# A change to a kernel

A Trainium2 kernel in raw Bass. Each change is traced through the code before it is run; then its result is given, and at the end why.

## The inputs

From the reference program:

~~~python
kernel_name = 'mk_cond_seq_d2_seqx_r4_3ef755'
~~~

The reference program's inputs, by name, type and shape:

~~~text
x: float32 [16, 256, 256]
itok_B_6_14: int32 [16]
itok_B_34_63: int32 [16]
fside_Bx16xSxS_0: float32 [16, 16, 256, 256]
mask_Bx1xSxS_bk0: bool [16, 1, 256, 256]
L0_cond_ln_g: float32 [256]
L0_cond_ln_b: float32 [256]
L0_cond_subj_emb: float32 [32, 64]
L0_cond_hyp_w1: float32 [64, 128]
L0_cond_hyp_b1: float32 [128]
L0_cond_hyp_w2: float32 [128, 128]
L0_cond_hyp_b2: float32 [128]
L0_cond_sty_w1: float32 [128, 64]
L0_cond_sty_b1: float32 [64]
L0_cond_sty_w2: float32 [64, 512]
L0_cond_sty_b2: float32 [512]
L0_cond_router_w: float32 [256, 8]
L0_cond_exp_w1: float32 [8, 256, 1024]
L0_cond_exp_b1: float32 [8, 1024]
L0_cond_exp_w2: float32 [8, 1024, 256]
L0_cond_exp_b2: float32 [8, 256]
L1_cond_W_ada: float32 [256, 512]
L1_cond_b_ada: float32 [512]
L1_cond_Wq: float32 [256, 256]
L1_cond_bq: float32 [256]
L1_cond_Wk: float32 [256, 256]
L1_cond_bk: float32 [256]
L1_cond_Wv: float32 [256, 256]
L1_cond_bv: float32 [256]
L1_cond_Wo: float32 [256, 256]
L1_cond_bo: float32 [256]
L1_cond_W1: float32 [256, 1024]
L1_cond_b1: float32 [1024]
L1_cond_W2: float32 [1024, 256]
L1_cond_b2: float32 [256]
L1_cond_g2: float32 [256]
L1_cond_beta2: float32 [256]
~~~

## The kernel

This version passes the check below. Parts that the changes do not touch are left out, as marked.

~~~python
from contextlib import ExitStack
import numpy as np
import concourse.bass as bass
from concourse import mybir
F32 = mybir.dt.float32
F32R = mybir.dt.float32r
I32 = mybir.dt.int32
U32 = mybir.dt.uint32
U8 = mybir.dt.uint8
ALU = mybir.AluOpType
ACT = mybir.ActivationFunctionType
X = mybir.AxisListType.X
P = 128
B, T, D = 16, 256, 256
J = T // P
C = D // P
E, FF = 8, 1024
F = FF // P
K = 2
H, HD = 16, 16
SUBJ, SE, SH = 32, 64, 128
REGION = B * T + P
TILES = (K * B * T - P) // P + E
MAGIC = 8388608.0
MASKED = -3.0e38
LN_G, LN_B, HYP_B1, HYP_B2, STY_B1, STY_B2 = 0, 2, 4, 5, 6, 7
ADA_B, Q_B, K_B, FF_B1, LN2_G, LN2_B = 11, 15, 17, 19, 27, 29
FREQ, PART, VECS = 31, 32, 33
IDENT, BELOW, ONES, SLOT, TILE_NO, REGION_ROW, SPREAD, CONSTS = 0, 128, 256, 384, 392, 464, 472, 728
class Steps:
    def __init__(self, eng, sem, base=0):
        self.eng, self.sem, self.at = eng, sem, base
    def did(self, instruction):
        self.at = self.at + 1
# ... lines 35 to 41 left out
def wait_alone(eng, sem, value):
    if isinstance(value, int):
        eng.wait_ge(sem, value)
    else:
        value = eng.to_reg(value)
        eng.wait_ge(sem, 1)
        eng.wait_ge(sem, value)
def wait_free(eng, sem, value, alone=False):
    if isinstance(value, int):
        if value > 0:
            eng.wait_ge(sem, value)
    elif alone:
        wait_alone(eng, sem, value)
    else:
        eng.wait_ge(sem, value)
def exists(n):
    return not isinstance(n, int) or 0 <= n < B
def neighbour(n, h, ahead):
    h = h + ahead
    return (n + h // H if h // H else n), h % H
def entries(eng, step):
    for n in range(-2, 3):
        step(n, n % 2)
# ... lines 65 to 71 stand in the diff
def condition_and_route(nc, ctx, io, keep):
    sems = {}
    def sem(name):
        if name not in sems:
            sems[name] = ctx.enter_context(nc.semaphore(name))
        return sems[name]
    def sb(name, shape, dt=F32):
        return ctx.enter_context(nc.sbuf_tensor(name, shape, dt))
    def bank(name):
        return ctx.enter_context(nc.psum_tensor(name, [P, 512], F32))
    const, vec = keep["const"], keep["vec"]
    ident = const[:, IDENT:IDENT + P]
# ... lines 84 to 88 left out
    w1 = sb("w1", [P, E, C * FF])
    w2 = sb("w2", [P, E, F * D])
# ... lines 91 to 106 left out
    hT, h2T = [columns[:, i, :].rearrange("p (c t) -> p c t", c=C) for i in range(2)]
# ... lines 108 to 138 left out
    htokT = {n: sb(f"htokT_{n}", [P, C, P], F32R) for n in ("hi", "lo")}
    hidT = {n: sb(f"hidT_{n}", [P, FF], F32R) for n in ("hi", "lo")}
    w1_part = {n: sb(f"w1_{n}", [P, PARTS, 512], F32R) for n in ("hi", "lo")}
    w2_part = {n: sb(f"w2_{n}", [P, PARTS, 512], F32R) for n in ("hi", "lo")}
    b1 = [sb(f"b1_row{i}", [P, FF]) for i in range(2)]
    b2 = [sb(f"b2_row{i}", [P, D]) for i in range(2)]
# ... lines 145 to 181 left out
        for par in range(2):
# ... lines 183 to 197 left out
            row = io["b2"][bass.ds(expert_of(tile.t), 1), :].rearrange("e n -> (e n)")
# ... lines 199 to 261 left out
                    pool.tensor_tensor(w2_part["lo"][:, k, :], w2_piece(e, k), w2_part["hi"][:, k, :].bitcast(F32),
                                       ALU.subtract).then_inc(sem("w2_split"), 1)
# ... lines 264 to 296 left out
            act.activation(htokT["hi"][:], ps_t[:, 0:C * P].rearrange("p (c m) -> p c m", c=C), ACT.Copy).then_inc(sem("htokT_upper"), 1)
# ... lines 298 to 301 left out
                act.activation(hidT["hi"][:, i * 512:(i + 1) * 512], ps_th[i][:, :], ACT.Relu).then_inc(sem("hidT_upper"), 1)
# ... lines 303 to 306 left out
                act.activation(w1_part["hi"][:, k, :], w1_piece(e, k), ACT.Copy).then_inc(sem("w1_upper"), 1)
# ... lines 308 to 311 left out
                act.activation(w2_part["hi"][:, k, :], w2_piece(e, k), ACT.Copy).then_inc(sem("w2_upper"), 1)
# ... lines 313 to 325 left out
    def _(pe):
# ... lines 327 to 361 left out
        def turn_in(tile):
            t = tile.t
            pe.wait_ge(sem(f"tile_in{tile.par}"), 16 * (tile.before + 1))
            if isinstance(t, int) and t == 0:
# ... lines 366 to 368 left out
                pe.wait_ge(sem("htokT_split"), t)
# ... lines 370 to 376 stand in the diff
                i, c = k // C, k % C
# ... lines 378 to 384 stand in the diff
        def turn_hidden(t):
            pe.wait_ge(sem("hid_ready"), 2 * (t + 1))
            wait_free(pe, sem("hidT_split"), 2 * t)
            for f in range(F):
                last = pe.transpose(ps_th[f // 4][:, (f % 4) * P:(f % 4 + 1) * P], hid[:, f * P:(f + 1) * P], ident)
            last.then_inc(sem("hid_turned"), 1)
        def down(t):
            pe.wait_ge(sem("hidT_split"), 2 * (t + 1))
            wait_free(pe, sem("y_ready"), t)
# ... lines 394 to 400 stand in the diff
        def body(tile):
# ... lines 402 to 412 left out
    def _(dve):
        xn = keep["xn"]
        dve.wait_ge(consts_in, consts_need)
        cond_vector(nc, dve, cond, vec, ps_h0, ps_h1, gamma, beta, keep, sem)
# ... lines 417 to 553 left out
                dve.scalar_tensor_tensor(hidT["lo"][:, cols], ps_th[i][:, :], 0.0, hidT["hi"][:, cols].bitcast(F32),
                                         ALU.max, ALU.subtract).then_inc(sem("hidT_split"), 1)
# ... lines 556 to 565 left out
            dve.tensor_tensor(w1_part["lo"][:, k, :], w1_piece(e, k), w1_part["hi"][:, k, :].bitcast(F32),
                              ALU.subtract).then_inc(sem("w1_split"), 1)
        def lower_tokens(t):
            dve.wait_ge(sem("htokT_upper"), t + 1)
            dve.tensor_tensor(htokT["lo"][:], ps_t[:, 0:C * P].rearrange("p (c m) -> p c m", c=C), htokT["hi"][:].bitcast(F32),
                              ALU.subtract).then_inc(sem("htokT_split"), 1)
# ... lines 572 to 577 left out
        def body(tile):
# ... lines 579 to 593 left out
                lower_w1(t + 1, e, 3)
# ... lines 595 to 600 stand in the diff
    def __init__(self, round_, offset):
        self.round, self.offset = round_, offset
        self.t = UNROLL * round_ + offset
        self.par = offset % 2
        self.before = UNROLL // 2 * round_ + offset // 2
# ... lines 606 to 653 left out
        last = pe.matmul(ps_a[:, m * B:(m + 1) * B], w["sty_w2"][:, m * P:(m + 1) * P], w["a3"][:, :], start=True, stop=True)
# ... lines 655 to 670 left out
def cond_vector(nc, dve, w, vec, ps_a, ps_b, gamma, beta, keep, sem):
# ... lines 672 to 684 left out
        last = dve.tensor_scalar(w["angle"][:, i, :], w["q"][:], vec[:, FREQ:FREQ + 1], None, ALU.mult)
    s.then(last)
    for i in range(2):
        last = dve.tensor_scalar(w["turns"][:, i, :], w["angle"][:, i, :], 1.0 / (2 * np.pi), 0.25 * i, ALU.mult, ALU.add)
# ... lines 689 to 706 left out
        last = dve.tensor_scalar(beta[:, c, :], ps_a[:, (C + c) * B:(C + c + 1) * B], vec[:, STY_B2 + C + c:STY_B2 + C + c + 1], None, ALU.add)
    s.then(last)
    s.then(dve.tensor_scalar(w["neg"][:], w["pre"][:], -1.0, None, ALU.mult))
    dve.tensor_tensor(w["low"][:], w["pre"][:], w["neg"][:], ALU.min).then_inc(sem("low_ready"), 1)
# ... lines 711 to 714 left out
    s.then(dve.tensor_scalar(w["half"][:], w["half"][:], 1.0, 0.5, ALU.add, ALU.mult))
    dve.tensor_tensor(w["wave"][:], w["half"][:], w["turns"][:], ALU.mult).then_inc(sem("wave_ready"), 1)
    dve.wait_ge(sem("cond_product"), 6)
    for c in range(C):
        dve.tensor_scalar(keep["scale"][:, c, :], ps_b[:, c * B:(c + 1) * B], vec[:, ADA_B + c:ADA_B + c + 1], 1.0, ALU.add, ALU.add)
# ... lines 720 to 727 stand in the diff
    sems = {}
    def sem(name):
        if name not in sems:
            sems[name] = ctx.enter_context(nc.semaphore(name))
        return sems[name]
    def sb(name, shape, dt=F32):
        return ctx.enter_context(nc.sbuf_tensor(name, shape, dt))
    def bank(name):
        return ctx.enter_context(nc.psum_tensor(name, [P, 512], F32))
    const, vec, gates, out_row = keep["const"], keep["vec"], keep["gates"], keep["out_row"]
    scale, shift, xn = keep["scale"], keep["shift"], keep["xn"]
    ident = const[:, IDENT:IDENT + P]
    x_rows = io["x"].rearrange("(b j p) d -> b p j d", j=J, p=P)
    out_rows = io["out"].rearrange("(b j p) d -> b p j d", j=J, p=P)
# ... lines 742 to 748 stand in the diff
    minus_half = sb("minus_half2", [P, J])
    row_now = sb("row_now", [P, K * J], U32)
    gate_now = sb("gate_now", [P, K * J])
    mod_now = sb("mod_now", [P, 2, C])
    x = sb("x", [P, J, D])
    picked_rows = sb("picked_rows", [P, K * J, D])
    src = sb("src", [P, J, D])
    stats, mv, rstd = sb("stats", [P, J, 6]), sb("mv", [P, J, 2]), sb("rstd", [P, J])
    xmT = [sb(f"xmT{i}", [P, C, T]) for i in range(2)]
    part = {n: sb(n, [P, C, T], F32R) for n in ("q_hi", "q_lo", "k_hi", "k_lo")}
    q_stack = [sb(f"q_stack{i}", [P, H // 2, T]) for i in range(2)]
    k_stack = [sb(f"k_stack{i}", [P, H // 2, T]) for i in range(2)]
    V_WIDE = (P // HD) * (P + HD)
# ... lines 762 to 773 stand in the diff
    ctx_raw = sb("ctx_raw", [P, C, T])
    ctxT = sb("ctxT", [P, C, T])
    x3 = sb("x3", [P, J, D])
# ... lines 777 to 791 stand in the diff
    @block.sync
    def _(sp):
        def load_x(n):
            wait_free(sp, sem("src_read"), n, alone=True)
            sp.dma_start(x[:], x_rows[bass.ds(n, 1)].rearrange("b p j d -> p (b j) d")).then_inc(sem("x2_in"), 16)
        def load_mask(n):
# ... lines 798 to 807 stand in the diff
                sp.wait_ge(sem(f"{which}_split"), 2 * C * (n + 1))
                for piece in ("hi", "lo"):
                    name = f"{which}_{piece}"
                    sp.dma_start(io[name].rearrange("(m p) t -> p m t", p=P), part[name][:].bitcast(F32)).then_inc(sem("split_sent"), 16)
            sp.wait_ge(sem("split_sent"), 64 * (n + 1))
            if n_int_or(n) >= 2:
                sp.wait_ge(sem("scores_done"), H * (n - 1))
            for which, dst, order in (("q", q_stack[par], ("hi", "lo", "hi", "lo")), ("k", k_stack[par], ("hi", "hi", "lo", "lo"))):
                for term, piece in enumerate(order):
                    rows = io[f"{which}_{piece}"].rearrange("(s i d) t -> i d s t", i=2, d=HD)
                    for i in range(2):
# ... lines 819 to 835 stand in the diff
    def _(pool):
# ... lines 837 to 841 left out
        def gather(n):
            wait_free(pool, sem("src_read"), n)
            wait_free(pool, sem("xmT_ready"), C * n)
            pool.tensor_copy(gate_now[:], gates[:, bass.ds(n, 1), :, :].rearrange("p b k j -> p (b k j)")).then_inc(sem("entry_cols"), 1)
            pool.tensor_copy(mod_now[:, 0, :], scale[:, :, bass.ds(n, 1)].rearrange("p c b -> p (c b)")).then_inc(sem("entry_cols"), 1)
            pool.tensor_copy(mod_now[:, 1, :], shift[:, :, bass.ds(n, 1)].rearrange("p c b -> p (c b)")).then_inc(sem("entry_cols"), 1)
            pool.tensor_copy(row_now[:], out_row[:, bass.ds(n, 1), :].rearrange("p b q -> p (b q)")).then_inc(sem("entry_cols"), 1)
            wait_alone(pool, sem("entry_cols"), 4 * (n + 1))
            for q in range(K * J):
                pool.indirect_dma_start(picked_rows[:, q, :], None, io["expert_out"],
# ... lines 852 to 860 stand in the diff
            wait_alone(pool, sem("mask_in"), 16 * (n + 1))
# ... lines 862 to 881 stand in the diff
        entries(pool, step)
    @block.scalar
    def _(act):
        for dst, name in ((wq, "wq"), (wk, "wk"), (wv, "wv")):
            act.dma_start(dst[:], io[name]).then_inc(sem("qkv_in"), 16)
# ... lines 887 to 910 stand in the diff
            wait_free(act, sem("split_sent"), 64 * n)
            for m in range(C):
                act.activation(part[f"{which}_hi"][:, m, :], ps_g[g][:, m * T:(m + 1) * T], ACT.Identity,
                               bias=shift_by[:, m:m + 1]).then_inc(sem(f"{which}_split"), 1)
        def take_ctx(n, g):
            act.wait_ge(sem("pv_done"), H * n + (g + 1) * (H // 2))
            wait_free(act, sem("ctxT_ready"), n)
# ... lines 918 to 934 stand in the diff
                if exists(ahead):
                    exponentials(ahead, head, par if head else 1 - par)
                if exists(n) and by_scalar(h):
                    take_probT(n, h)
                if h == 0 and exists(n - 1):
# ... lines 940 to 955 stand in the diff
        entries(act, step)
    @block.tensor
    def _(pe):
        def scores(n, h, par):
            if h == 0:
                wait_alone(pe, sem("stack_in"), 256 * (n + 1))
            wait_free(pe, sem("neg_ready"), J * (H * n + h - 1), alone=True)
            rows = slice((h % 2) * 64, (h % 2) * 64 + 64)
            for j in range(J):
                last = pe.matmul(ps_s[h % 2][:, j * T:(j + 1) * T], q_stack[par][rows, h // 2, j * P:(j + 1) * P].bitcast(F32R),
                                 k_stack[par][rows, h // 2, :].bitcast(F32R), start=True, stop=True)
            last.then_inc(sem("scores_done"), 1)
        def turn_probs(n, h):
            pe.wait_ge(sem("p_ready"), J * (H * n + h + 1))
            before, head = neighbour(n, h, -2)
            if exists(before):
# ... lines 972 to 978 stand in the diff
            g, i = h // (H // 2), h % (H // 2)
            if h == 0:
                pe.wait_ge(sem("v_ready"), J * (n + 1))
# ... lines 982 to 988 stand in the diff
            if by_scalar(h):
                eng.wait_ge(sem("pT_scalar"), 12 * n + h - h // 4 + 1)
            else:
# ... lines 992 to 1006 stand in the diff
            pe.wait_ge(sem("xn2_ready"), J * (n + 1))
# ... lines 1008 to 1020 stand in the diff
            last.then_inc(sem("wo_done"), 1)
        def query_or_key(n, par, which, w, g):
            if which == "q":
                pe.wait_ge(sem("xmT_ready"), C * (n + 1))
            else:
                wait_free(pe, sem("x3_ready"), n - 1)
            for m in range(C):
                for c in range(C):
                    last = pe.matmul(ps_g[g][:, m * T:(m + 1) * T], w[:, c, m * P:(m + 1) * P], xmT[par][:, c, :],
                                     start=(c == 0), stop=(c == C - 1))
            last.then_inc(sem(f"{which}_done"), 1)
        def values(n, par):
# ... lines 1033 to 1039 stand in the diff
            pe.wait_ge(sem("h_rows_ready"), J * (n + 1))
            if exists(n + 2):
# ... lines 1042 to 1068 stand in the diff
            for h in range(H):
                ahead, head = neighbour(n, h, 2)
                if exists(ahead):
                    scores(ahead, head, par if head >= 2 else 1 - par)
                if exists(n):
                    turn_probs(n, h)
                if isinstance(n, int) and n == 1 and h == 0:
                    pe.wait_ge(sem("setup_done"), 2)
# ... lines 1077 to 1082 left out
                        output(n - 1, 1 - par)
                if exists(n + 1):
# ... lines 1085 to 1093 stand in the diff
                    if h == 6:
# ... lines 1095 to 1102 stand in the diff
        pe.wait_ge(sem("setup_done"), 1)
        entries(pe, step)
    @block.vector
    def _(dve):
# ... lines 1107 to 1111 left out
            dve.wait_ge(sem("rows_in"), 16 * K * J * (n + 1))
# ... lines 1113 to 1132 left out
        def normalise(n):
            dve.wait_ge(sem("rstd_ready"), n + 1)
            for j in range(J):
                dve.tensor_scalar(xn[:, j, :], src[:, j, :], mv[:, j, 0:1], rstd[:, j:j + 1],
                                  ALU.subtract, ALU.mult).then_inc(sem("xn2_ready"), 1)
        def minimum(n, h, par):
            wait_alone(dve, sem("scores_done"), H * n + h + 1)
            if h % CHUNK == 0:
                wait_alone(dve, sem("bias_masked"), PIECES * n + h // CHUNK + 1)
# ... lines 1142 to 1153 stand in the diff
            wait_free(dve, sem("inv_turned"), n)
            s.did(dve.tensor_scalar(undefined[:], neg_max[par][:], 1e10, 0.0, ALU.mult, ALU.mult))
            s.then(dve.reciprocal(inv[:].rearrange("p j h -> p h j"), total[par][:]))
            dve.tensor_tensor(inv[:], inv[:], undefined[:].rearrange("p h j -> p j h"), ALU.add).then_inc(sem("inv_ready"), 1)
# ... lines 1158 to 1169 stand in the diff
                dve.scalar_tensor_tensor(part[f"{which}_lo"][:, m, :], ps_g[g][:, m * T:(m + 1) * T], shift_by[:, m:m + 1],
                                         part[f"{which}_hi"][:, m, :].bitcast(F32), ALU.add, ALU.subtract).then_inc(sem(f"{which}_split"), 1)
        def take_values(n, par):
            dve.wait_ge(sem("v_done"), n + 1)
            if n_int_or(n) >= 2:
# ... lines 1175 to 1186 stand in the diff
            for j in range(J):
                last = dve.bn_stats(stats2[:, j, :], x3[:, j, :])
            s.then_alone(last)
            wait_free(dve, sem("rstd2_ready"), n, alone=True)
            for j in range(J):
                last = dve.bn_aggr(mv2[:, j, :], stats2[:, j, :])
# ... lines 1193 to 1223 stand in the diff
            dve.tensor_scalar(wq[:], wq[:], 1.0 / 4, None, ALU.mult)
# ... lines 1225 to 1232 stand in the diff
                prepare_attention()
            for h in range(H):
                ahead, head = neighbour(n, h, 1)
                if exists(ahead):
# ... lines 1237 to 1242 stand in the diff
                    if h == 1:
# ... lines 1244 to 1246 left out
                    if h == 4:
# ... lines 1248 to 1269 stand in the diff
                        combine_first(n + 2)
                    if h == 13:
                        combine_second(n + 2)
                    if h == 14:
# ... lines 1274 to 1279 stand in the diff
def n_int_or(n):
    return n if isinstance(n, int) else B
def layers(nc, io):
    with ExitStack() as ctx:
        keep = {
            "const": ctx.enter_context(nc.sbuf_tensor("const", [P, CONSTS], F32)),
            "vec": ctx.enter_context(nc.sbuf_tensor("vec", [P, VECS], F32)),
            "gates": ctx.enter_context(nc.sbuf_tensor("gates", [P, B, K, J], F32)),
            "out_row": ctx.enter_context(nc.sbuf_tensor("out_row", [P, B, K * J], U32)),
            "scale": ctx.enter_context(nc.sbuf_tensor("scale", [P, C, B], F32)),
            "shift": ctx.enter_context(nc.sbuf_tensor("shift", [P, C, B], F32)),
            "xn": ctx.enter_context(nc.sbuf_tensor("xn", [P, J, D], F32)),
            "consts_in": ctx.enter_context(nc.semaphore("consts_in")),
        }
        io["dispatch"] = nc.dram_tensor("dispatch", (E * REGION, D), F32, kind="Internal").ap()
        io["expert_out"] = nc.dram_tensor("expert_out", (TILES * P, D), F32, kind="Internal").ap()
        for name in ("q_hi", "q_lo", "k_hi", "k_lo"):
            io[name] = nc.dram_tensor(name + "_rows", (D, T), F32, kind="Internal").ap()
# ... lines 1298 to 1301 left out
def kernel(**inputs):
# ... lines 1303 to 1314 left out
    const = np.zeros((P, CONSTS), np.float32)
# ... lines 1316 to 1322 left out
    vec = np.concatenate([columns(first(n)) for n in ("ln_g", "ln_b", "hyp_b1", "hyp_b2", "sty_b1", "sty_b2")]
# ... lines 1324 to 1344 left out
    io = {k: nc.dram_tensor(k + "_dram", v.shape, mybir.dt.from_np(v.dtype), kind="ExternalInput").ap() for k, v in arrays.items()}
    io["out"] = nc.dram_tensor("out_dram", (B * T, D), F32, kind="ExternalOutput").ap()
    layers(nc, io)
    result = run_bass_kernel_spmd(nc, [{k + "_dram": v for k, v in arrays.items()}], core_ids=[0])
    return result.results[0]["out_dram"].reshape(B, T, D)
~~~

## The check

Each version is built for the chip and then run in the instruction-level simulator with its race detector on. The run must end, and the outputs must be finite and agree with the reference within bounds. A version can fail by a data race, a semaphore race, a deadlock, NaN or inf, wrong values, a read of memory that it has not written, or a refusal by the build. The simulator fills memory that was never written with NaN and refuses most reads of bytes that still belong to an earlier tile.

## Change 1, to the kernel above

~~~diff
--- before.py
+++ after.py
@@ -65,7 +65,7 @@
     with eng.Fori(1, B // 2 - 2) as i:
         step(2 * i + 1, 1)
         step(2 * i + 2, 0)
-    for n in range(B - 3, B + 1):
+    for n in range(B - 3, B + 2):
         step(n, n % 2)
 def spread(ap, shape, at):
     return ap.unsqueeze(at).to_broadcast(shape)
@@ -370,7 +370,6 @@
             for c in range(C):
                 last = pe.transpose(ps_t[:, c * P:(c + 1) * P], htok[tile.par][:, c * P:(c + 1) * P], ident)
             last.then_inc(sem("tile_turned"), 1)
-        passes = (("hi", "hi"), ("hi", "lo"), ("lo", "hi"))
         def up(t):
             pe.wait_ge(sem("htokT_split"), t + 1)
             for k in range(PARTS):
@@ -378,7 +377,7 @@
                 pe.wait_ge(sem("w1_split"), PARTS * t + k + 1)
                 if c == 0:
                     wait_free(pe, sem("hid_ready"), 2 * t + i - 1)
-                for n, (a, b) in enumerate(passes):
+                for n, (a, b) in enumerate(PASSES):
                     last = pe.matmul(ps_h[i][:, :], htokT[a][:, c, :], w1_part[b][:, k, :],
                                      start=(c == 0 and n == 0), stop=(c == C - 1 and n == 2))
                 last.then_inc(sem("w1_used"), 1)
@@ -394,7 +393,7 @@
             for k in range(PARTS):
                 pe.wait_ge(sem("w2_split"), PARTS * t + k + 1)
                 for f in (2 * k, 2 * k + 1):
-                    for n, (a, b) in enumerate(passes):
+                    for n, (a, b) in enumerate(PASSES):
                         last = pe.matmul(ps_y[:, 0:D], hidT[a][:, f * P:(f + 1) * P], w2_part[b][:, k, (f % 2) * D:(f % 2 + 1) * D],
                                          start=(f == 0 and n == 0), stop=(f == F - 1 and n == 2))
                 last.then_inc(sem("w2_used"), 1)
@@ -595,6 +594,7 @@
             if a_tile(t - 1):
                 take_out(tile.ahead(-1))
         tile_loop(dve, body)
+PASSES = (("hi", "hi"), ("hi", "lo"), ("lo", "hi"))
 PARTS = 4
 UNROLL = 4
 class Tile:
@@ -720,8 +720,9 @@
         last = dve.tensor_scalar(keep["shift"][:, c, :], ps_b[:, (C + c) * B:(C + c + 1) * B],
                                  vec[:, ADA_B + C + c:ADA_B + C + c + 1], None, ALU.add)
     s.then(last)
-CHUNK = 4
+CHUNK = 2
 PIECES = H // CHUNK
+RING = PIECES // 2
 def by_scalar(h):
     return h % 4 != 3
 def transformer(nc, ctx, io, keep):
@@ -742,7 +743,8 @@
     bias_rows = io["bias"].rearrange("b h (j p) k -> b p h j k", p=P)
     mask_rows = io["mask"].rearrange("b (j p) k -> b p j k", p=P)
     wq, wk, wv, wo = [sb(n, [P, C, D]) for n in ("wq", "wk", "wv", "wo")]
-    w1, w2 = sb("ff1", [P, C, FF]), sb("ff2", [P, F, D])
+    w1 = {n: sb(f"ff1_{n}", [P, C, FF], F32R) for n in ("hi", "lo")}
+    w2 = {n: sb(f"ff2_{n}", [P, F, D], F32R) for n in ("hi", "lo")}
     bv, bo, b2 = [sb(n, [P, D]) for n in ("bv", "bo", "b2")]
     q_b = sb("q_b", [P, C])
     tanh_b = sb("tanh_b", [P, F])
@@ -762,12 +764,12 @@
     v_pad = [sb(f"v_pad{i}", [P, J, C, V_WIDE]) for i in range(2)]
     mask = sb("mask", [P, J, T // 4], U32)
     mask_f = sb("mask_f", [P, J, T])
-    bias = sb("bias", [P, PIECES, CHUNK, J * T])
+    bias = sb("bias", [P, RING, CHUNK, J * T])
     neg = [sb(f"neg{i}", [P, J, T]) for i in range(2)]
     neg_max = [sb(f"neg_max{i}", [P, H, J]) for i in range(2)]
     total = [sb(f"total{i}", [P, H, J]) for i in range(2)]
-    prob = [sb(f"prob{i}", [P, J, T]) for i in range(4)]
-    probT = [sb(f"probT{i}", [P, J, T]) for i in range(4)]
+    prob = [sb(f"prob{i}", [P, J, T]) for i in range(2)]
+    probT = [sb(f"probT{i}", [P, J, T]) for i in range(2)]
     undefined = sb("undefined", [P, H, J])
     inv = sb("inv", [P, J, H])
     invT = sb("invT", [H, T])
@@ -777,15 +779,18 @@
     x3b = sb("x3b", [P, J, D])
     stats2, mv2, rstd2 = sb("stats2", [P, J, 6]), sb("mv2", [P, J, 2]), sb("rstd2", [P, J])
     h_rows = sb("h_rows", [P, J, D])
-    hT = sb("hT", [P, C, T])
+    hT = h_rows[:]
+    hT_part = {n: sb(f"hT_{n}", [P, C, T], F32R) for n in ("hi", "lo")}
     tanh_f = sb("tanh_f", [P, 4, T])
     up_f = sb("up_f", [P, 4, T])
-    act_f = sb("act_f", [P, F, T])
-    result = sb("result", [P, J, D])
+    act_part = {n: sb(f"act_{n}", [P, F, T], F32R) for n in ("hi", "lo")}
+    result = x3b
     ps_s = [bank(f"ps_s{i}") for i in range(2)]
     ps_p = [bank(f"ps_p{i}") for i in range(2)]
     ps_ctx = [bank(f"ps_ctx{i}") for i in range(2)]
     ps_g = [bank(f"ps_g{i}") for i in range(2)]
+    w1_raw = [buf[:].rearrange("p f t -> p (f t)") for buf in (up_f, tanh_f)]
+    w2_raw = [buf[:].rearrange("p j d -> p (j d)") for buf in (ctx_raw, x3, x3b, h_rows)]
     def halves(ap):
         return ap.rearrange("p (i n) -> p i n", i=2)
     block = ctx.enter_context(nc.Block())
@@ -798,10 +803,10 @@
             wait_free(sp, sem("mask_taken"), n, alone=True)
             sp.dma_start(mask[:], mask_rows[bass.ds(n, 1)].rearrange("b p j k -> p (b j) k")).then_inc(sem("mask_in"), 16)
         def load_bias(n, c):
-            wait_free(sp, sem("neg_ready"), J * (H * (n - 1) + CHUNK * (c + 1)), alone=True)
-            sp.dma_start(bias[:, c, :, :].rearrange("p h (j k) -> p h j k", j=J),
+            wait_free(sp, sem("neg_ready"), J * (H * n + CHUNK * (c - RING + 1)), alone=True)
+            sp.dma_start(bias[:, c % RING, :, :].rearrange("p h (j k) -> p h j k", j=J),
                          bias_rows[bass.ds(n, 1), :, c * CHUNK:(c + 1) * CHUNK].rearrange("b p h j k -> p (b h) j k")
-                         ).then_inc(sem(f"bias_in{c}"), 16)
+                         ).then_inc(sem(f"bias_in{c % RING}"), 16)
         def stack(n, par):
             wait_free(sp, sem("stack_in"), 16 * 16 * n, alone=True)
             for which in ("q", "k"):
@@ -819,17 +824,28 @@
                         at = i * 64 + term * HD
                         sp.dma_start(dst[at:at + HD, :, :], rows[i]).then_inc(sem("stack_in"), 16)
         def step(n, par):
+            starting = isinstance(n, int) and n < 0
             if exists(n + 2):
                 load_x(n + 2)
+            if exists(n):
+                load_bias(n, RING)
+                load_bias(n, RING + 1)
+            if exists(n - 2):
+                sp.wait_ge(sem("result_ready"), n - 1)
+                sp.dma_start(out_rows[bass.ds(n - 2, 1)].rearrange("b p j d -> p (b j) d"), result[:]).then_inc(sem("out_sent"), 16)
             if exists(n + 1):
-                load_bias(n + 1, 0)
                 load_mask(n + 1)
+                if starting:
+                    load_bias(n + 1, 0)
+            if exists(n):
+                load_bias(n, RING + 2)
+            if exists(n + 1):
                 stack(n + 1, 1 - par)
-                for c in range(1, PIECES):
+            if exists(n):
+                load_bias(n, RING + 3)
+            if exists(n + 1):
+                for c in range(1 if starting else 0, RING):
                     load_bias(n + 1, c)
-            if exists(n - 1):
-                sp.wait_ge(sem("result_ready"), n)
-                sp.dma_start(out_rows[bass.ds(n - 1, 1)].rearrange("b p j d -> p (b j) d"), result[:]).then_inc(sem("out_sent"), 16)
         entries(sp, step)
         sp.wait_ge(sem("out_sent"), 16 * B)
     @block.gpsimd
@@ -852,9 +868,9 @@
                                         bass.IndirectOffsetOnAxis(ap=row_now[:, q:q + 1], axis=0),
                                         bounds_check=TILES * P - 1, oob_is_err=False).then_inc(sem("rows_in"), 16)
         def add_mask(n, c):
-            pool.wait_ge(sem(f"bias_in{c}"), 16 * (n + 1))
+            wait_alone(pool, sem(f"bias_in{c % RING}"), 16 * (2 * n + c // RING + 1))
             pool.wait_ge(sem("mask_taken"), n + 1)
-            pool.tensor_tensor(bias[:, c, :, :], bias[:, c, :, :],
+            pool.tensor_tensor(bias[:, c % RING, :, :], bias[:, c % RING, :, :],
                                spread(mask_f[:].rearrange("p j k -> p (j k)"), [P, CHUNK, J * T], 1), ALU.add
                                ).then_inc(sem("bias_masked"), 1)
         def take_mask(n):
@@ -862,20 +878,26 @@
             wait_free(pool, sem("bias_masked"), PIECES * n, alone=True)
             pool.tensor_scalar(mask_f[:], mask[:].bitcast(U8), MASKED, None, ALU.mult).then_inc(sem("mask_taken"), 1)
         def step(n, par):
+            starting = isinstance(n, int) and n < 0
+            if exists(n):
+                add_mask(n, RING - 1)
+                add_mask(n, RING)
             if exists(n - 1):
                 rsqrt(rstd2, mv2, "var2_ready", "rstd2_ready", n - 1)
             if exists(n):
-                add_mask(n, PIECES - 1)
+                add_mask(n, RING + 1)
             if exists(n + 2):
                 gather(n + 2)
-            starting = isinstance(n, int) and n < 0
+            if exists(n):
+                add_mask(n, RING + 2)
+                add_mask(n, RING + 3)
             if exists(n + 1):
                 take_mask(n + 1)
                 add_mask(n + 1, 0)
             if exists(n + 2) and starting:
                 rsqrt(rstd, mv, "var_ready", "rstd_ready", n + 2)
             if exists(n + 1):
-                for c in range(1, PIECES - 1):
+                for c in range(1, RING - 1):
                     add_mask(n + 1, c)
             if exists(n + 2) and not starting:
                 rsqrt(rstd, mv, "var_ready", "rstd_ready", n + 2)
@@ -887,24 +909,27 @@
         act.wait_ge(sem("rows_in"), 16 * K * J)
         for i, dst in enumerate((bv, bo, b2)):
             act.dma_start(dst[:], io["rows"][i].partition_broadcast(P)).then_inc(sem("layer_in"), 16)
-        for dst, name in ((wo, "wo"), (w1, "ff_w1"), (w2, "ff_w2")):
-            act.dma_start(dst[:], io[name]).then_inc(sem("layer_in"), 16)
+        act.dma_start(wo[:], io["wo"]).then_inc(sem("layer_in"), 16)
+        for c, dst in enumerate(w1_raw):
+            act.dma_start(dst, io["ff_w1"][:, c, :]).then_inc(sem("layer_in"), 16)
+        for i, dst in enumerate(w2_raw):
+            act.dma_start(dst, io["ff_w2"][:, 2 * i:2 * i + 2, :].rearrange("p f d -> p (f d)")).then_inc(sem("layer_in"), 16)
         def exponentials(n, h, par):
             act.wait_ge(sem("neg_ready"), J * (H * n + h + 1))
-            wait_free(act, sem("p_turned"), H * n + h - 3)
-            for j in range(J):
-                act.activation(prob[h % 4][:, j, :], neg[h % 2][:, j, :], ACT.Exp, scale=-1.0,
+            wait_free(act, sem("p_turned"), H * n + h - 1)
+            for j in range(J):
+                act.activation(prob[h % 2][:, j, :], neg[h % 2][:, j, :], ACT.Exp, scale=-1.0,
                                bias=neg_max[par][:, h, j:j + 1], accum_out=total[par][:, h, j:j + 1]).then_inc(sem("p_ready"), 1)
         def take_probT(n, h):
             act.wait_ge(sem("p_turned"), H * n + h + 1)
-            wait_free(act, sem("pv_done"), H * n + h - 3)
-            act.activation(probT[h % 4][:], halves(ps_p[h % 2][:, :]), ACT.Copy).then_inc(sem("pT_scalar"), 1)
+            wait_free(act, sem("pv_done"), H * n + h - 1)
+            act.activation(probT[h % 2][:], halves(ps_p[h % 2][:, :]), ACT.Copy).then_inc(sem("pT_scalar"), 1)
         def modulate(n, par):
             act.wait_ge(sem("xnT2_done"), n + 1)
             act.wait_ge(sem("entry_cols"), 4 * (n + 1))
             wait_free(act, sem("wo_done"), n - 1)
             for c in range(C):
-                act.activation(xmT[par][:, c, :], ps_g[0][:, c * T:(c + 1) * T], ACT.Identity, bias=mod_now[:, 1, c:c + 1],
+                act.activation(xmT[par][:, c, :], ps_g[1][:, c * T:(c + 1) * T], ACT.Identity, bias=mod_now[:, 1, c:c + 1],
                                scale=mod_now[:, 0, c:c + 1]).then_inc(sem("xmT_ready"), 1)
         def upper(n, which, g, shift_by):
             act.wait_ge(sem(f"{which}_done"), n + 1)
@@ -918,17 +943,22 @@
             act.activation(ctx_raw[:, g, :], ps_ctx[g][:, 0:T], ACT.Copy).then_inc(sem("ctx_taken"), 1)
         def take_hT(n):
             act.wait_ge(sem("h_turned"), n + 1)
-            wait_free(act, sem("ff1_done"), 4 * n)
+            wait_free(act, sem("hT_split"), n)
             for c in range(C):
-                act.activation(hT[:, c, :], ps_g[1][:, c * T:(c + 1) * T], ACT.Identity, bias=vec[:, LN2_B + c:LN2_B + c + 1],
+                act.activation(hT[:, c, :], ps_g[0][:, c * T:(c + 1) * T], ACT.Identity, bias=vec[:, LN2_B + c:LN2_B + c + 1],
                                scale=vec[:, LN2_G + c:LN2_G + c + 1]).then_inc(sem("hT2_ready"), 1)
         def tanh(n, pair):
             act.wait_ge(sem("ff1_done"), 4 * n + pair + 1)
-            wait_free(act, sem("act_ready"), F * n + 2 * (pair - 1))
+            wait_free(act, sem("gelu_ready"), 4 * n + pair - 1)
             for i in range(2):
                 f = 2 * pair + i
-                act.activation(tanh_f[:, f % 4, :], ps_g[pair % 2][:, i * T:(i + 1) * T], ACT.Tanh, bias=tanh_b[:, f:f + 1],
+                act.activation(tanh_f[:, f % 4, :], ps_g[1 - pair % 2][:, i * T:(i + 1) * T], ACT.Tanh, bias=tanh_b[:, f:f + 1],
                                scale=0.851).then_inc(sem("tanh2_ready"), 1)
+        def upper_gelu(n, pair):
+            act.wait_ge(sem("gelu_ready"), 4 * n + pair + 1)
+            wait_free(act, sem("ff2_done"), n)
+            at = 2 * pair % 4
+            act.activation(act_part["hi"][:, 2 * pair:2 * pair + 2, :], up_f[:, at:at + 2, :], ACT.Copy).then_inc(sem("act_upper"), 1)
         def step(n, par):
             for h in range(H):
                 ahead, head = neighbour(n, h, 1)
@@ -940,16 +970,20 @@
                     take_ctx(n - 1, 1)
                 if h == 8 and exists(n):
                     take_ctx(n, 0)
+                if isinstance(n, int) and n == 0 and h == 8:
+                    act.wait_ge(sem("setup_done"), 2)
                 if exists(n + 1):
                     if h == 2:
                         modulate(n + 1, 1 - par)
                     if h == 4:
-                        upper(n + 1, "q", 0, q_b)
+                        upper(n + 1, "q", 1, q_b)
                     if h == 5:
-                        upper(n + 1, "k", 1, vec[:, K_B:K_B + C])
+                        upper(n + 1, "k", 0, vec[:, K_B:K_B + C])
                 if exists(n - 1):
                     if h == 6:
                         take_hT(n - 1)
+                    if 9 <= h < 13:
+                        upper_gelu(n - 1, h - 9)
                     if 7 <= h < 11:
                         tanh(n - 1, h - 7)
         act.wait_ge(sem("setup_done"), 1)
@@ -972,7 +1006,7 @@
                 wait_probT(pe, before, head)
             for kt in range(J):
                 for j in range(J):
-                    last = pe.transpose(ps_p[h % 2][:, kt * T + j * P:kt * T + (j + 1) * P], prob[h % 4][:, j, kt * P:(kt + 1) * P], ident)
+                    last = pe.transpose(ps_p[h % 2][:, kt * T + j * P:kt * T + (j + 1) * P], prob[h % 2][:, j, kt * P:(kt + 1) * P], ident)
             last.then_inc(sem("p_turned"), 1)
         def weigh(n, h, par):
             wait_probT(pe, n, h)
@@ -982,7 +1016,7 @@
             if i == 0:
                 wait_free(pe, sem("ctx_taken"), C * n + g - 1)
             for kt in range(J):
-                last = pe.matmul(ps_ctx[g][:, 0:T], v_pad[par][:, kt, g, i * P:(i + 1) * P], probT[h % 4][:, kt, :],
+                last = pe.matmul(ps_ctx[g][:, 0:T], v_pad[par][:, kt, g, i * P:(i + 1) * P], probT[h % 2][:, kt, :],
                                  start=(i == 0 and kt == 0), stop=(i == H // 2 - 1 and kt == J - 1))
             last.then_inc(sem("pv_done"), 1)
         def wait_probT(eng, n, h):
@@ -992,15 +1026,15 @@
                 eng.wait_ge(sem("pT_vector"), 4 * n + h // 4 + 1)
         def turn_inv(n):
             pe.wait_ge(sem("inv_ready"), n + 1)
-            wait_free(pe, sem("result_ready"), n)
-            for j in range(J):
-                last = pe.transpose(ps_g[0][0:H, j * P:(j + 1) * P], inv[:, j, :], ident)
+            wait_free(pe, sem("gelu_ready"), 4 * n)
+            for j in range(J):
+                last = pe.transpose(ps_g[1][0:H, j * P:(j + 1) * P], inv[:, j, :], ident)
             last.then_inc(sem("inv_turned"), 1)
         def spread_inv(n):
             wait_alone(pe, sem("invT_ready"), n + 1)
-            wait_free(pe, sem("act_ready"), F * n, alone=True)
+            wait_free(pe, sem("result_ready"), n, alone=True)
             for m in range(C):
-                last = pe.matmul(ps_g[1][:, m * T:(m + 1) * T], const[0:H, SPREAD + m * P:SPREAD + (m + 1) * P], invT[:, :],
+                last = pe.matmul(ps_g[0][:, m * T:(m + 1) * T], const[0:H, SPREAD + m * P:SPREAD + (m + 1) * P], invT[:, :],
                                  start=True, stop=True)
             last.then_inc(sem("inv_spread"), 1)
         def turn_x(n):
@@ -1008,13 +1042,13 @@
             wait_free(pe, sem("invT_ready"), n - 1)
             for c in range(C):
                 for j in range(J):
-                    last = pe.transpose(ps_g[0][:, c * T + j * P:c * T + (j + 1) * P], xn[:, j, c * P:(c + 1) * P], ident)
+                    last = pe.transpose(ps_g[1][:, c * T + j * P:c * T + (j + 1) * P], xn[:, j, c * P:(c + 1) * P], ident)
             last.then_inc(sem("xnT2_done"), 1)
         def output(n, par):
             pe.wait_ge(sem("ctxT_ready"), n + 1)
             for j in range(J):
                 for m in range(C):
-                    sums = ps_g[1][:, j * D + m * P:j * D + (m + 1) * P]
+                    sums = ps_g[0][:, j * D + m * P:j * D + (m + 1) * P]
                     for c in range(C):
                         pe.matmul(sums, ctxT[:, c, j * P:(j + 1) * P], wo[:, c, m * P:(m + 1) * P], start=(c == 0), stop=False)
                     last = pe.matmul(sums, xmT[par][:, m, j * P:(j + 1) * P], ident, start=False, stop=True)
@@ -1033,7 +1067,7 @@
             pe.wait_ge(sem("q_split"), 2 * C * (n + 1))
             for kt in range(J):
                 for c in range(C):
-                    last = pe.matmul(ps_g[0][:, kt * D:(kt + 1) * D], xmT[par][:, c, kt * P:(kt + 1) * P], wv[:, c, :],
+                    last = pe.matmul(ps_g[1][:, kt * D:(kt + 1) * D], xmT[par][:, c, kt * P:(kt + 1) * P], wv[:, c, :],
                                      start=(c == 0), stop=(c == C - 1))
             last.then_inc(sem("v_done"), 1)
         def turn_h(n):
@@ -1042,27 +1076,30 @@
                 pe.wait_ge(sem("k_split"), 2 * C * (n + 3))
             for c in range(C):
                 for j in range(J):
-                    last = pe.transpose(ps_g[1][:, c * T + j * P:c * T + (j + 1) * P], h_rows[:, j, c * P:(c + 1) * P], ident)
+                    last = pe.transpose(ps_g[0][:, c * T + j * P:c * T + (j + 1) * P], h_rows[:, j, c * P:(c + 1) * P], ident)
             last.then_inc(sem("h_turned"), 1)
         def feed_up(n, pair):
             if pair == 0:
-                pe.wait_ge(sem("hT2_ready"), C * (n + 1))
+                pe.wait_ge(sem("hT_split"), n + 1)
                 if exists(n + 2):
                     pe.wait_ge(sem("v_ready"), J * (n + 3))
             elif pair >= 2:
-                pe.wait_ge(sem("act_ready"), F * n + 2 * (pair - 1))
+                pe.wait_ge(sem("gelu_ready"), 4 * n + pair - 1)
             for i in range(2):
                 f = 2 * pair + i
                 for c in range(C):
-                    last = pe.matmul(ps_g[pair % 2][:, i * T:(i + 1) * T], w1[:, c, f * P:(f + 1) * P], hT[:, c, :],
-                                     start=(c == 0), stop=(c == C - 1))
+                    for k, (a, b) in enumerate(PASSES):
+                        last = pe.matmul(ps_g[1 - pair % 2][:, i * T:(i + 1) * T], w1[a][:, c, f * P:(f + 1) * P], hT_part[b][:, c, :],
+                                         start=(c == 0 and k == 0), stop=(c == C - 1 and k == 2))
             last.then_inc(sem("ff1_done"), 1)
         def feed_down(n, quarter):
             j, half = quarter // 2, quarter % 2
-            pe.wait_ge(sem("act_ready"), F * n + (F if quarter else F // 2 + 2))
+            pe.wait_ge(sem("gelu_ready"), 4 * n + 4)
+            pe.wait_ge(sem("act_split"), 4 * n + (4 if quarter else 2))
             for f in range(4 * half, 4 * half + 4):
-                last = pe.matmul(ps_g[0][:, j * D:(j + 1) * D], act_f[:, f, j * P:(j + 1) * P], w2[:, f, :],
-                                 start=(f == 0), stop=(f == F - 1))
+                for k, (a, b) in enumerate(PASSES):
+                    last = pe.matmul(ps_g[0][:, j * D:(j + 1) * D], act_part[a][:, f, j * P:(j + 1) * P], w2[b][:, f, :],
+                                     start=(f == 0 and k == 0), stop=(f == F - 1 and k == 2))
             if quarter == 3:
                 last.then_inc(sem("ff2_done"), 1)
         def step(n, par):
@@ -1085,9 +1122,9 @@
                     if h == 2:
                         turn_x(n + 1)
                     if h == 4:
-                        query_or_key(n + 1, 1 - par, "q", wq, 0)
+                        query_or_key(n + 1, 1 - par, "q", wq, 1)
                     if h == 5:
-                        query_or_key(n + 1, 1 - par, "k", wk, 1)
+                        query_or_key(n + 1, 1 - par, "k", wk, 0)
                     if h == 6:
                         values(n + 1, 1 - par)
                 if exists(n - 1):
@@ -1095,8 +1132,8 @@
                         turn_h(n - 1)
                     if 7 <= h < 11:
                         feed_up(n - 1, h - 7)
-                    if 11 <= h < 15:
-                        feed_down(n - 1, h - 11)
+                    if h >= 12:
+                        feed_down(n - 1, h - 12)
                 before, head = neighbour(n, h, -1)
                 if exists(before):
                     weigh(before, head, par if head < H - 1 else 1 - par)
@@ -1142,12 +1179,12 @@
             wait_free(dve, sem("p_ready"), J * (H * n + h - 1), alone=True)
             for j in range(J):
                 dve.tensor_tensor_reduce(neg[h % 2][:, j, :], ps_s[h % 2][:, j * T:(j + 1) * T],
-                                         bias[:, h // CHUNK, h % CHUNK, j * T:(j + 1) * T], -1.0, -MASKED,
+                                         bias[:, h // CHUNK % RING, h % CHUNK, j * T:(j + 1) * T], -1.0, -MASKED,
                                          ALU.add, ALU.min, neg_max[par][:, h, j:j + 1]).then_inc(sem("neg_ready"), 1)
         def take_probT(n, h):
             dve.wait_ge(sem("p_turned"), H * n + h + 1)
-            wait_free(dve, sem("pv_done"), H * n + h - 3)
-            dve.tensor_copy(probT[h % 4][:], halves(ps_p[h % 2][:, :])).then_inc(sem("pT_vector"), 1)
+            wait_free(dve, sem("pv_done"), H * n + h - 1)
+            dve.tensor_copy(probT[h % 2][:], halves(ps_p[h % 2][:, :])).then_inc(sem("pT_vector"), 1)
         def inverse(n, par):
             s = chain("inv_step", 2, n)
             dve.wait_ge(sem("p_ready"), J * H * (n + 1))
@@ -1158,12 +1195,12 @@
         def take_inv(n):
             dve.wait_ge(sem("inv_turned"), n + 1)
             wait_free(dve, sem("inv_spread"), n)
-            dve.tensor_copy(invT[:], ps_g[0][0:H, 0:T]).then_inc(sem("invT_ready"), 1)
+            dve.tensor_copy(invT[:], ps_g[1][0:H, 0:T]).then_inc(sem("invT_ready"), 1)
         def scale_ctx(n):
             dve.wait_ge(sem("inv_spread"), n + 1)
             dve.wait_ge(sem("ctx_taken"), C * (n + 1))
             wait_free(dve, sem("wo_done"), n)
-            dve.tensor_tensor(ctxT[:], ctx_raw[:], halves(ps_g[1][:, :]), ALU.mult).then_inc(sem("ctxT_ready"), 1)
+            dve.tensor_tensor(ctxT[:], ctx_raw[:], halves(ps_g[0][:, :]), ALU.mult).then_inc(sem("ctxT_ready"), 1)
         def lower(n, which, g, shift_by):
             dve.wait_ge(sem(f"{which}_split"), C * (2 * n + 1))
             for m in range(C):
@@ -1175,12 +1212,12 @@
                 dve.wait_ge(sem("pv_done"), H * (n - 1))
             for kt in range(J):
                 dve.tensor_tensor(v_pad[par][:, kt, :, :].rearrange("p g (i w) -> p g i w", w=P + HD)[:, :, :, 0:HD],
-                                  ps_g[0][:, kt * D:(kt + 1) * D].rearrange("p (g i w) -> p g i w", g=C, w=HD),
+                                  ps_g[1][:, kt * D:(kt + 1) * D].rearrange("p (g i w) -> p g i w", g=C, w=HD),
                                   bv[:].rearrange("p (g i w) -> p g i w", g=C, w=HD), ALU.add).then_inc(sem("v_ready"), 1)
         def residual(n):
             dve.wait_ge(sem("wo_done"), n + 1)
             wait_free(dve, sem("h_rows_ready"), J * n)
-            dve.tensor_tensor(x3[:], halves(ps_g[1][:, :]), spread(bo[:], [P, J, D], 1), ALU.add).then_inc(sem("x3_ready"), 1)
+            dve.tensor_tensor(x3[:], halves(ps_g[0][:, :]), spread(bo[:], [P, J, D], 1), ALU.add).then_inc(sem("x3_ready"), 1)
         def moments(n):
             s = chain("ln2_step", 2, n)
             wait_alone(dve, sem("x3_ready"), n + 1)
@@ -1193,31 +1230,39 @@
             s.then(last)
             dve.tensor_scalar(mv2[:, :, 1], mv2[:, :, 1], 1e-5, None, ALU.add).then_inc(sem("var2_ready"), 1)
         def prepare_sum(n):
-            wait_free(dve, sem("result_ready"), n)
+            wait_free(dve, sem("out_sent"), 16 * n)
             dve.tensor_tensor(x3b[:], x3[:], spread(b2[:], [P, J, D], 1), ALU.add).then_inc(sem("x3b_ready"), 1)
         def normalise2(n):
             dve.wait_ge(sem("rstd2_ready"), n + 1)
-            wait_free(dve, sem("h_turned"), n)
+            wait_free(dve, sem("hT_split"), n)
             for j in range(J):
                 dve.tensor_scalar(h_rows[:, j, :], x3[:, j, :], mv2[:, j, 0:1], rstd2[:, j:j + 1],
                                   ALU.subtract, ALU.mult).then_inc(sem("h_rows_ready"), 1)
+        def split_hT(n):
+            dve.wait_ge(sem("hT2_ready"), C * (n + 1))
+            wait_free(dve, sem("ff1_done"), 4 * n)
+            dve.tensor_copy(hT_part["hi"][:], hT).then_inc(sem("hT_upper"), 1)
+            dve.wait_ge(sem("hT_upper"), n + 1)
+            dve.tensor_tensor(hT_part["lo"][:], hT, hT_part["hi"][:].bitcast(F32), ALU.subtract).then_inc(sem("hT_split"), 1)
         def gelu(n, pair):
             dve.wait_ge(sem("tanh2_ready"), F * n + 2 * pair + 2)
-            wait_free(dve, sem("act_ready"), F * n + 2 * (pair - 1))
+            wait_free(dve, sem("act_split"), 4 * n + pair - 1)
             for i in range(2):
                 f = 2 * pair + i
-                dve.tensor_scalar(up_f[:, f % 4, :], ps_g[pair % 2][:, i * T:(i + 1) * T], vec[:, FF_B1 + f:FF_B1 + f + 1], None,
+                dve.tensor_scalar(up_f[:, f % 4, :], ps_g[1 - pair % 2][:, i * T:(i + 1) * T], vec[:, FF_B1 + f:FF_B1 + f + 1], None,
                                   ALU.add).then_inc(sem("up_ready"), 1)
             dve.wait_ge(sem("up_ready"), F * n + 2 * pair + 2)
-            if pair == 0:
-                wait_free(dve, sem("ff2_done"), n)
-            for i in range(2):
-                f = 2 * pair + i
-                dve.scalar_tensor_tensor(act_f[:, f, :], tanh_f[:, f % 4, :], 1.0, up_f[:, f % 4, :], ALU.add, ALU.mult).then_inc(sem("act_ready"), 1)
+            at = 2 * pair % 4
+            dve.scalar_tensor_tensor(up_f[:, at:at + 2, :], tanh_f[:, at:at + 2, :], 1.0, up_f[:, at:at + 2, :],
+                                     ALU.add, ALU.mult).then_inc(sem("gelu_ready"), 1)
+        def lower_gelu(n, pair):
+            dve.wait_ge(sem("act_upper"), 4 * n + pair + 1)
+            at = 2 * pair % 4
+            dve.tensor_tensor(act_part["lo"][:, 2 * pair:2 * pair + 2, :], up_f[:, at:at + 2, :],
+                              act_part["hi"][:, 2 * pair:2 * pair + 2, :].bitcast(F32), ALU.subtract).then_inc(sem("act_split"), 1)
         def finish(n):
             dve.wait_ge(sem("ff2_done"), n + 1)
             dve.wait_ge(sem("x3b_ready"), n + 1)
-            wait_free(dve, sem("out_sent"), 16 * n)
             dve.tensor_tensor(result[:], halves(ps_g[0][:, :]), x3b[:], ALU.add).then_inc(sem("result_ready"), 1)
         def prepare_attention():
             dve.wait_ge(sem("qkv_in"), 16 * 3)
@@ -1225,8 +1270,20 @@
             dve.tensor_scalar(q_b[:], vec[:, Q_B:Q_B + C], 1.0 / 4, None, ALU.mult)
             dve.tensor_scalar(tanh_b[:], vec[:, FF_B1:FF_B1 + F], 0.851, None, ALU.mult).then_inc(sem("setup_done"), 1)
         def prepare_rest():
-            dve.wait_ge(sem("layer_in"), 16 * 6)
-            dve.tensor_scalar(w2[:], w2[:], 0.5, None, ALU.mult).then_inc(sem("setup_done"), 1)
+            dve.wait_ge(sem("layer_in"), 16 * 10)
+            for c in range(C):
+                dve.tensor_copy(w1["hi"][:, c, :], w1_raw[c]).then_inc(sem("w_upper"), 1)
+            for i in range(4):
+                dve.tensor_scalar(w2["hi"][:, 2 * i:2 * i + 2, :].rearrange("p f d -> p (f d)"), w2_raw[i], 0.5, None,
+                                  ALU.mult).then_inc(sem("w_upper"), 1)
+            dve.wait_ge(sem("w_upper"), C + 4)
+            for c in range(C):
+                dve.tensor_tensor(w1["lo"][:, c, :], w1_raw[c], w1["hi"][:, c, :].bitcast(F32), ALU.subtract)
+            for i in range(4):
+                last = dve.scalar_tensor_tensor(w2["lo"][:, 2 * i:2 * i + 2, :].rearrange("p f d -> p (f d)"), w2_raw[i], 0.5,
+                                                w2["hi"][:, 2 * i:2 * i + 2, :].rearrange("p f d -> p (f d)").bitcast(F32),
+                                                ALU.mult, ALU.subtract)
+            last.then_inc(sem("setup_done"), 1)
         def step(n, par):
             if isinstance(n, int) and n == -1:
                 normalise(0)
@@ -1237,6 +1294,8 @@
                     minimum(ahead, head, par if head else 1 - par)
                 if exists(n) and not by_scalar(h):
                     take_probT(n, h)
+                if exists(n - 2) and h == 0:
+                    finish(n - 2)
                 if exists(n - 1):
                     if h == 0:
                         take_inv(n - 1)
@@ -1248,22 +1307,23 @@
                         moments(n - 1)
                     if h == 5:
                         normalise2(n - 1)
+                    if h == 6:
+                        split_hT(n - 1)
                     if 8 <= h < 12:
                         gelu(n - 1, h - 8)
+                    if 9 <= h < 13:
+                        lower_gelu(n - 1, h - 9)
                     if h == 12:
                         prepare_sum(n - 1)
-                    if h == 15:
-                        finish(n - 1)
                 if exists(n + 1):
                     if h == 0 and not (isinstance(n, int) and n == -1):
                         normalise(n + 1)
                     if h == 5:
-                        lower(n + 1, "q", 0, q_b)
+                        lower(n + 1, "q", 1, q_b)
                     if h == 6:
                         if isinstance(n, int) and n == -1:
                             dve.wait_ge(sem("v_zeroed"), 2)
-                            prepare_rest()
-                        lower(n + 1, "k", 1, vec[:, K_B:K_B + C])
+                        lower(n + 1, "k", 0, vec[:, K_B:K_B + C])
                         take_values(n + 1, 1 - par)
                 if exists(n + 2):
                     if h == 12:
@@ -1274,6 +1334,9 @@
                         input_moments(n + 2)
                 if h == H - 1 and exists(n):
                     inverse(n, par)
+                if isinstance(n, int) and n == -1 and h == H - 1:
+                    prepare_rest()
+                    dve.wait_ge(sem("setup_done"), 2)
         for i in range(2):
             dve.memset(v_pad[i][:], 0.0).then_inc(sem("v_zeroed"), 1)
         entries(dve, step)
~~~

### Trace

1. Hunks in order.
- Entry loop: the last static range becomes `range(B - 3, B + 2)`, so step 17 is added.
- `passes` becomes the global `PASSES`.
- `CHUNK = 2`, `PIECES = 8`, `RING = 4`.
- FF weights split into F32R `hi`/`lo`; `bias` becomes a ring of 4; `prob` and `probT` go from 4 buffers to 2.
- `hT` aliases `h_rows`, `result` aliases `x3b`; new `hT_part`, `act_part`, and views `w1_raw` and `w2_raw`.
- SP: bias loads reordered onto `bias_in0..3`; the output DMA moves to step n+2.
- Pool: masks reordered. Act: raw weight DMAs on `layer_in`, `upper_gelu`, `ps_g` banks swapped, a `setup_done` wait.
- PE: swapped banks, three-pass FF, `feed_down` at h 12..15.
- DVE: `split_hT`, `lower_gelu`, a new `gelu`, `finish` at the next step's h=0, and `prepare_rest` moved from n=-1, h=6 to n=-1, h=15.

2. Space, per partition. `ff1` +8 KiB, `ff2` +8, `act` +8, `hT` +2; `bias` 32 to 16 KiB is -16, `prob` -4, `probT` -4, `result` -2. The net is 0, so the SBUF total stays as it was. The views match: `up_f` holds 4*256 = 1024 = FF floats, and each `w2_raw` buffer holds 512 = 2*D floats.

3. Entries. The static head gives -2..2, the Fori pairs 3..12, the tail 13..17. At n=17 only `exists(n - 2)` holds: SP sends entry 15 on `result_ready` 16, and DVE runs `finish(15)` at h=0. On PE, `neighbour(17, 0, -1)` gives (16, 15), which does not exist. The final `out_sent` wait of 16*B has 16 sends to meet it.

4. Does the bias ring overwrite live data? `load_bias(n, c)` waits for `J * (H * n + CHUNK * (c - RING + 1))`. For c=4 that is heads 0 and 1 of entry n read, which is piece 0 in slot 0. For c=0 of entry n it is H*n-6, so piece 4 (heads 8, 9) of the previous entry has been read. Pool waits on `bias_in{c % RING}` for 16*(2n + c//RING + 1): 16 for (0,0), 32 for (0,4), 48 for (1,0). One slot has one load in flight, since a reload follows the consumer. The counts agree.

5. Two-deep `prob`. `exponentials(n, h)` waits `p_turned` H*n+h-1, which means heads through h-2 are transposed, and slot h%2 was last used by h-2. `take_probT` waits `pv_done` H*n+h-1, the same distance. PE weighs head h-2 in step h-1, before the copy of head h is needed, so no cycle forms here.

6. GELU chain. At h=9 DVE runs `gelu(1)` then `lower_gelu(0)`; Act runs `upper_gelu(0)` then `tanh(2)`. `tanh(2)` waits `gelu_ready` 4n+1, met by `gelu(0)` at h=8. `gelu(2)` waits `act_split` 4n+1, issued by DVE at h=9, before `gelu(2)` at h=10. `feed_up(2)` waits `gelu_ready` 4n+1 and reuses bank `ps_g[1]`, whose readers `tanh(0)` and `gelu(0)` are finished by then. No loop of waits appears.

7. `finish(n-2)` at h=0 of step n precedes `take_inv(n-1)` on DVE. PE's `spread_inv(n-1)` waits `result_ready` n-1 before writing `ps_g[0]`, which closes reuse of the bank holding the down product. `prepare_sum` waits `out_sent` 16*n before rewriting `x3b`, now also `result`. SP reaches that send early in its step, ahead of `stack`.

8. Setup counts. Act issues 3 row broadcasts, `wo`, 2 `w1_raw` and 4 `w2_raw`: 10 DMAs, matching `16 * 10`. `w_upper` gets C + 4 = 6 increments and is waited at 6. `setup_done` gets one from `prepare_attention` and one from the last lower part, so 2 is reachable.

9. Does `take_ctx(0, 0)` overwrite raw weights in `ctx_raw`, since Act's new `setup_done` wait stands after it? `take_ctx` waits `pv_done` 8, which needs `neg_ready` of heads 1..7, and DVE issues those minima only after `dve.wait_ge(sem("setup_done"), 2)`. The raw reads come earlier on DVE, a strict FIFO engine by the Trainium skill, and the last of them has then completed. That path is ordered through DVE.

10. What waits left with the moved `prepare_rest`? Before the change, DVE at n=-1, h=6 ran `v_zeroed`, then `prepare_rest()`, whose first line waited `layer_in` for all six loads, then `lower(n + 1, "k", ...)` and `take_values(n + 1, 1 - par)`. Now h=6 runs `v_zeroed`, `lower` and `take_values(0, 0)` with no `layer_in` wait; that wait comes at h=15.

11. What does `take_values(0)` read? Its operands are `ps_g[1]` and `bv[:].rearrange(...)`. `bv` is filled by `act.dma_start(dst[:], io["rows"][i].partition_broadcast(P)).then_inc(sem("layer_in"), 16)`. The waits in `take_values(0)` are only `v_done` 1; the `n_int_or(n) >= 2` branch is skipped. `v_done` comes from `values(0)` on PE, which waits `q_split` and multiplies `xmT` with `wv`; `wv` arrives under `qkv_in`, a different semaphore.

12. Could another path order the `bv` load? PE's `setup_done` 1 comes from `prepare_attention`, which waits `qkv_in` 48 only. Act's own activations, such as `modulate(0)` and `upper(0)`, follow the issue of the load on Act's queue. Issue is not landing: the Trainium skill's DMA page says the full completion increment is what shows that data has landed, and that completion is not FIFO per issuing engine. No printed wait on `layer_in` other than `prepare_rest`'s exists. The left-out DVE lines 1244-1246 stand in the `exists(n - 1)` branch, false at n=-1. Lines 1107-1111 and 1113-1132, around the combining of rows, are unseen; the printed wait there is on `rows_in`.

13. So the `bv` DMA write and the DVE read at n=-1, h=6 have no ordering edge. Even if the transfer lands early in simulated time, that is timing and not a semaphore. `bo` and `b2` are read at later entries, after h=15's wait, so those two stay ordered. `wo` is first read by `output(0)` in step 1, past PE's `setup_done` 2 wait.

14. Weighing. Space, ring counts, two-deep buffers and the GELU chain close. The missing `layer_in` wait before `take_values(0)` holds on every schedule, since no chain joins the load's completion to the read, and it is met in the prologue entry. The forecast is a data race on `bv` between Act's DMA and DVE.

Verdict before the run: it fails with a data race (chance of passing: 6 in 100).

### Result

The version failed with a data race.

~~~text
RaceCondition: Single-core race (core 0)
READ(bv) without proper synchronization with prior op WRITE(bv) that updates layer_in to 16, but this READ only waited on layer_in >= 0. The prior op is SDMA packets on HWDGE queue of Activation (qActDynamicHW) engines 0,1,2,3,4,5,6,7,8,9,10,11,12,13,14,15 (#35 on engine 0).
Prior Instruction I-6129 : ACT DMACopy wait:S[rows_in]>=64 out=[dt.float32@bv_set:[[256, 128], [1, 256]]] in=[dt.float32@rows_dram_set:[[0, 128], [1, 256]]] queue=qActDynamicHW mode=Copy oob_is_err=True cce_op=AluOpType.bypass single_packet=False ant_dge_precooked=True  update:S[layer_in]+=16
Current Instruction I-10669 : DVE TensorTensor wait:S[v_done]>=1 out=[dt.float32@v_pad0_set:[[4608, 128], [144, 16], [1, 16]]] in=[dt.float32@ps_g1_set:[[512, 128], [1, 256]], dt.float32@bv_set:[[256, 128], [1, 256]]] op=AluOpType.add  update:S[v_ready]++1
~~~

## Trying a fix

Steps 10 to 13 found this fault. The READ is `take_values(0, 0)` on DVE, waiting only for `v_done` 1; the WRITE is Act's load of `bv`, updating `layer_in`. The repair tried here restores a `layer_in` wait before that read. A count of 48 could mix increments of all ten loads, so it must be 160.

~~~diff
--- before.py
+++ after.py
@@ -1324,4 +1324,5 @@
                         if isinstance(n, int) and n == -1:
                             dve.wait_ge(sem("v_zeroed"), 2)
+                            dve.wait_ge(sem("layer_in"), 16 * 10)
                         lower(n + 1, "k", 0, vec[:, K_B:K_B + C])
                         take_values(n + 1, 1 - par)
~~~

With all ten increments of 16 present, `bv` has landed before `take_values(0, 0)` reads it. The loads need only `rows_in` 64 from the first gather, so the earlier wait should close no cycle; the version before the change also waited there. No count or buffer changes, and the wait in `prepare_rest` stays as a harmless repeat. The main risk is another fault in the rings or swapped banks that this race hid; none was found in the printed lines. Chance of passing: 86 in 100.

The patched version deadlocked.

~~~text
DeadlockException: Deadlock detected!
simulate(): machine quiescent with 31 timeline(s) still parked — deadlock:
  core 0 I-10884: parked on SemWait { wait: SyncWait { sync_type: semaphore, id: 211, ant_name: Some("hT2_ready"), wait_mode: sem_ge_imm, wait_value: Some(2), wait_reg: None }, receive_overhead_ns: 7 }
  core 0 I-10886: parked on DeviceAcquire { device: Engine { engine: DVE, component: WAIT_STAGE }, role: OTHER, parts: DeviceParts { mask: 65535, mode: 0 } }
  core 0 I-10888: parked on DeviceAcquire { device: Engine { engine: DVE, component: WAIT_STAGE }, role: OTHER, parts: DeviceParts { mask: 65535, mode: 0 } }
  core 0 I-10889: parked on DeviceAcquire { device: Engine { engine: DVE, component: WAIT_STAGE }, role: OTHER, parts: DeviceParts { mask: 65535, mode: 0 } }
[cut]
~~~

### A second try, on top of the first

The first try's fault is gone; a deadlock that it hid now shows. I-10884 is parked on `hT2_ready` at 2, the wait of `split_hT(0)`, which change 1 put on DVE at n=1, h=6; the three other printed timelines queue behind DVE's WAIT_STAGE. The message is cut after them. Act's `take_hT(0)` gives that count after `h_turned` 1. PE's `turn_h(0)` first waits `k_split` at 2 * C * 3 = 12. By then `lower` has served keys 0 and 1, so 8 is reached and Act's `upper` adds 2: 10. The last 2 come from `lower(2, "k")`, which stands behind `split_hT(0)` on DVE at that same h=6. The split has to follow that call. The `k_split` wait guards bank `ps_g[0]` and must stay, so moving the split to h=7 is the repair; `gelu(0)` comes only at h=8.

~~~diff
--- before.py
+++ after.py
@@ -1308,5 +1308,5 @@
                     if h == 5:
                         normalise2(n - 1)
-                    if h == 6:
+                    if h == 7:
                         split_hT(n - 1)
                     if 8 <= h < 12:
~~~

At h=7 DVE has already issued `lower(n + 1, "k")` and `take_values`, so `turn_h` and `take_hT` can proceed. DVE's `take_probT` at h=7 needs `turn_probs(7)`, which PE issues before `feed_up(0)` waits on `hT_split`, so no new cycle appears. Counts and space stay the same. `normalise2` still waits `hT_split` before rewriting `h_rows`. A later race, or wrong values from the three-pass products, could still be hidden behind the deadlock. Chance of passing: 82 in 100.

The patched version passed the check.

The run confirms that with both patches the check passes; the patched version was not run on a chip. Both faults are cured. The wait for 160 orders more than `bv` needs: `take_values(0, 0)` now also waits for nine other loads, because all ten share `layer_in`. It makes the wait in `prepare_rest` redundant.

## Why change 1 failed

The DMA page of the Trainium skill and the message give the rule: a read of DMA-written bytes is ordered by a wait, on the reader's engine or on one that it waits for, that shows that transfer's full increment to have arrived, and here the read of `bv` had no such wait. Before the change, `prepare_rest()` stood ahead of `take_values` and supplied it.

The deadlock has its own rule: an in-order queue must not wait for what depends on work queued behind it.

A chip could be harmed: `bv` could be added before it has landed, giving wrong values in entry 0 (not run).

The trace in hindsight. The forecast of a data race was right. Steps 10 to 13 decided it and hold.

The trace listed `split_hT` in step 1 but never followed it, and so missed the deadlock behind the race, which the first try's run showed. The patched version calls `split_hT` one head later and lacks it. Step 6's "No loop of waits appears" holds only for the waits it lists: `feed_up(0)`, at the head of that chain, waits on `hT_split`. Step 14 is false where it says that the GELU chain closes. The first try's forecast missed it too, although all the lines concerned are printed.

The first result settles step 12's doubt about left-out lines: none ordered the `bv` load.

To carry over. When a setup routine is moved later on an engine, list every load its waits covered and check that each reader now ahead of it is still ordered after that load's completion, by its own wait or through another engine's. For a stage added to an in-order queue, check that its wait does not depend on work queued behind it.
